# A change to a kernel

A Trainium2 kernel in Tile for eight cores. Each change is traced through the code before it is run; then its result is given, and at the end why.

## The inputs

From the reference program:

~~~python
kernel_name = 'mk_audio_tower_d1_tok_audfeat512_r4_81dd2d'
~~~

The reference program's inputs, by name, type and shape, before any split over the cores:

~~~text
x: bfloat16 [32, 125, 24]
L0_tok_W: bfloat16 [128, 120]
L0_tok_b: bfloat16 [128]
L0_tok_gamma: bfloat16 [128]
L0_tok_beta: bfloat16 [128]
L0_attn_Wq: bfloat16 [128, 128]
L0_attn_bq: bfloat16 [128]
L0_attn_Wk: bfloat16 [128, 128]
L0_attn_bk: bfloat16 [128]
L0_attn_Wv: bfloat16 [128, 128]
L0_attn_bv: bfloat16 [128]
L0_attn_Wo: bfloat16 [128, 128]
L0_attn_bo: bfloat16 [128]
L0_ffn_gate_w: bfloat16 [16, 128]
L0_ffn_re_w1: bfloat16 [16, 128, 512]
L0_ffn_re_b1: bfloat16 [16, 512]
L0_ffn_re_w2: bfloat16 [16, 512, 128]
L0_ffn_re_b2: bfloat16 [16, 128]
L0_ffn_se_w1: bfloat16 [2, 128, 512]
L0_ffn_se_b1: bfloat16 [2, 512]
L0_ffn_se_w2: bfloat16 [2, 512, 128]
L0_ffn_se_b2: bfloat16 [2, 128]
~~~

## The kernel

This version passes the check below.

~~~python
import contextlib
import ml_dtypes
import numpy as np
import concourse.bass as bass
import concourse.tile as tile
from concourse import mybir
from concourse.masks import make_identity
BF = mybir.dt.bfloat16
F32 = mybir.dt.float32
ACTF = mybir.ActivationFunctionType
OP = mybir.AluOpType
AX = mybir.AxisListType
T, NB, NT, H, F, E, SH = 121, 4, 484, 128, 512, 16, 2
PN = 2 * T
NE = E + SH
ALL8 = [list(range(8))]
def input_shard_spec():
    return {"x": (("core_a", "core_b", "hbm"), None, None)}
def _consts():
    p = np.arange(128)
    ident = np.eye(128, dtype=np.float32)
    cols = np.zeros((128, 8), np.float32)
    cols[:, 0] = (p // 16) % 2 == 0
    cols[:, 1] = (p // 16) % 2 == 1
    cols[:, 2] = -(p % 32 == 16).astype(np.float32)
    cols[:, 3] = -(p % 32 == 0).astype(np.float32)
    cols[:, 4] = p == 127
    cols[:, 5] = -0.5 * (p != 127)
    a = np.concatenate([cols, 2 * ident], 1).astype(ml_dtypes.bfloat16)
    blk = (p[:, None] // 16 == p[None, :] // 16).astype(np.float32)
    cen = ident - 1.0 / 128
    cen0 = cen.copy()
    cen0[:, 127] = 0.0
    mean = np.full((128, 128), 1.0 / 128, np.float32)
    b = np.concatenate([blk, cen, cen0, mean], 1).astype(ml_dtypes.bfloat16)
    return a, b
def kernel(tc, ins, outs):
    nc = tc.nc
    V, S, G, PE = nc.vector, nc.scalar, nc.gpsimd, nc.tensor
    out = outs[0]
    ca_np, cb_np = _consts()
    ca_d = nc.inline_tensor(ca_np, name="ca_tab")
    cb_d = nc.inline_tensor(cb_np, name="cb_tab")
    ET = mybir.EngineType
    with contextlib.ExitStack() as st:
        st.enter_context(tc.manual_schedule(engines={ET.PE, ET.Activation, ET.DVE, ET.SP}))
        cp = st.enter_context(tc.sbuf_pool(name="const", bufs=1))
        wp = st.enter_context(tc.sbuf_pool(name="weights", bufs=1))
        idt = cp.tile([128, 128], BF, name="idt")
        make_identity(nc, idt[:])
        idb = idt[:]
        fr = cp.tile([T, NB, 120], BF, name="fr")
        def ldx(i):
            nc.sync.dma_start(out=fr[:, 2 * i : 2 * i + 2, :], in_=bass.AP(ins["x"][:, :, :].tensor, 6000 * i, [[24, T], [3000, 2], [1, 120]]))
        ldx(0)
        wc = cp.tile([128, 120], BF, name="wc")
        nc.scalar.dma_start(out=wc[:], in_=ins["L0_tok_W"][:, :])
        ldx(1)
        ca = cp.tile([128, 136], BF, name="ca")
        idb2 = ca[:, 8:136]
        vecs = cp.tile([128, 8], BF, name="vecs")
        def ldvec(eng, i, k):
            eng.dma_start(out=vecs[:, i : i + 1], in_=ins[k][:].rearrange("(p o) -> p o", o=1))
        ldvec(nc.scalar, 0, "L0_tok_b")
        S.preload_act_table_set("natural_log_exp_and_others")
        for i, k in enumerate(("L0_tok_gamma", "L0_tok_beta", "L0_attn_bq", "L0_attn_bk", "L0_attn_bv", "L0_attn_bo")):
            ldvec(G, i + 1, k)
        cb = cp.tile([128, 512], BF, name="cb")
        nc.sync.dma_start(out=cb[:], in_=cb_d[:, :])
        blk, cen, cen0, onem = (cb[:, 128 * i : 128 * i + 128] for i in range(4))
        wa = cp.tile([128, 4, 128], BF, name="wa")
        for i, k in enumerate("qkvo"):
            nc.sync.dma_start(out=wa[:, i, :], in_=ins["L0_attn_W" + k][:, :])
        nc.sync.dma_start(out=ca[:], in_=ca_d[:, :])
        gw = cp.tile([16, 128], BF, name="gw")
        nc.sync.dma_start(out=gw[:], in_=ins["L0_ffn_gate_w"][:, :])
        w1 = wp.tile([128, NE, F], BF, name="w1")
        w1b = wp.tile([127, NE, F], BF, name="w1b")
        w1p = wp.tile([128, NE, F], BF, name="w1p")
        w2 = wp.tile([128, NE, 4, H], BF, name="w2")
        groups = [("se", 0, 2, 0), ("re", 0, 4, 2), ("re", 4, 8, 6), ("re", 8, 12, 10), ("re", 12, 16, 14)]
        b2 = cp.tile([128, 128], BF, name="b2")
        V.memset(b2[:], 0.0)
        def load_group(pre, lo, hi, s):
            n = hi - lo
            s1 = ins[f"L0_ffn_{pre}_w1"][lo:hi]
            nc.sync.dma_start(out=w1[:, s : s + n, :], in_=s1.rearrange("e p f -> p e f"))
            nc.sync.dma_start(
                out=w1b[:, s : s + n, :],
                in_=bass.AP(s1.tensor, lo * H * F + 127 * F, [[0, 127], [H * F, n], [1, F]]),
            )
            nc.sync.dma_start(out=w1p[127:128, s : s + n, :], in_=ins[f"L0_ffn_{pre}_b1"][lo:hi, :].rearrange("(o e) f -> o e f", o=1))
            nc.sync.dma_start(
                out=w2[:, s : s + n, :, :],
                in_=ins[f"L0_ffn_{pre}_w2"][lo:hi].rearrange("e (p c) h -> p e c h", c=4),
            )
        eps = cp.tile([128, 2], F32, name="eps")
        V.memset(eps[:, 0:1], 1e-5)
        V.memset(eps[:, 1:2], 1e-6)
        nhalf = cp.tile([128, 1], F32, name="nhalf")
        V.memset(nhalf[:], -0.5)
        eps5, eps6 = eps[:, 0:1], eps[:, 1:2]
        PT = cp.tile([128, NB, 8, 128], BF, name="PT")
        V.memset(PT[:, :, :, T:128], 0.0)
        NM = cp.tile([T, NB, 256], BF, name="NM")
        V.memset(NM[:], 0.0)
        vaug = cp.tile([T, NB, 8, 17], BF, name="vaug")
        V.memset(vaug[:], 1.0)
        gbuf = [cp.tile([128, 4, 256], BF, name=f"gb{i}") for i in range(3)]
        for g in gbuf:
            V.memset(g[:, :, PN:256], 0.0)
        p2 = st.enter_context(tc.psum_pool(name="psL2", bufs=2))
        pa = st.enter_context(tc.psum_pool(name="psA", bufs=1))
        pz = st.enter_context(tc.psum_pool(name="psZ", bufs=1))
        ps = contextlib.ExitStack()
        pb = ps.enter_context(tc.psum_pool(name="psB", bufs=2))
        pc = ps.enter_context(tc.psum_pool(name="psC", bufs=2))
        def mm(o, l, r, start=True, stop=True):
            PE.matmul(o, l, r, start=start, stop=stop)
        acc0 = pz.tile([128, 4, 128], F32, tag="z", name="acc0")
        def warm(n, w=512):
            for _ in range(n):
                mm(acc0[:].rearrange("p j h -> p (j h)")[:, 0:w], idb, cb[:, 0:w])
        hv = [slice(PN * i, PN * i + PN) for i in range(2)]
        h = cp.tile([128, NT], F32, name="h")
        st6 = cp.tile([128, 2, 6], F32, name="st6")
        fT = cp.tile([120, NB, T], BF, name="fT")
        wcT = cp.tile([120, 128], BF, name="wcT")
        vf = cp.tile([128, 8], F32, name="vf")
        cf = cp.tile([128, 8], F32, name="cf")
        idf = cp.tile([128, 128], F32, name="idf")
        me, mo, ce, co, e127, lsc = (cf[:, i : i + 1] for i in range(6))
        cg_, cbe_, bq_, bk_, _, bo_ = (vf[:, i : i + 1] for i in range(1, 7))
        fps = [pb.tile([128, 2, 128], BF, tag="s", name="fps") for q in range(2)]
        wps = pc.tile([128, 128], BF, tag="n", name="wps")
        for b in range(2):
            PE.transpose(fps[0][0:120, b, 0:T], fr[:, b, :], idb[0:T, 0:T])
        PE.transpose(wps[0:120, :], wc[:], idb)
        for b in range(2):
            PE.transpose(fps[1][0:120, b, 0:T], fr[:, 2 + b, :], idb[0:T, 0:T])
        V.tensor_copy(fT[:, 0:2, :], fps[0][0:120, :, 0:T])
        V.tensor_copy(wcT[:], wps[0:120, :])
        V.tensor_copy(vf[:, 0:1], vecs[:, 0:1])
        V.tensor_copy(fT[:, 2:4, :], fps[1][0:120, :, 0:T])
        V.tensor_copy(idf[:], idb)
        for q in range(2):
            hps = p2.tile([128, PN], F32, tag="l2", name="hps")
            mm(hps[:], wcT[:], fT[:, 2 * q : 2 * q + 2, :].rearrange("p b t -> p (b t)"))
            S.activation(h[:, hv[q]], hps[:], ACTF.Relu, bias=vf[:, 0:1])
            V.bn_stats(st6[:, q, :], h[:, hv[q]])
        V.tensor_copy(w1[0:1, 0, 0:1], st6[0:1, 1, 0:1])
        stall = cp.tile([128, 8, 12], F32, name="stall")
        with tc.collective(replica_groups=ALL8, shared_outs=[stall[:]], sems=1) as cc:
            (recv,) = cc.sems
            inc = cc.remote_dma_broadcast_einops(stall[:], st6[:].rearrange("p q s -> p (q s)"), remote_sem=recv, repeat="R p f -> S p R f")
            cc.wait_inc(recv, inc, acquire=[stall[:]])
        for g in groups:
            load_group(*g)
        nc.sync.dma_start(out=b2[0:16, :], in_=ins["L0_ffn_re_b2"][:, :])
        nc.sync.dma_start(out=b2[16:18, :], in_=ins["L0_ffn_se_b2"][:, :])
        wT = cp.tile([128, 4, 128], BF, name="wT")
        wTps = pc.tile([128, 4, 128], BF, tag="n", name="wTps")
        for i in range(4):
            PE.transpose(wTps[:, i, :], wa[:, i, :], idb)
        S.activation(wT[:], wTps[:], ACTF.Copy)
        warm(2)
        gwf = cp.tile([16, 128], F32, name="gwf")
        gm = cp.tile([16, 2], F32, name="gm")
        ceng = cp.tile([128, 128], BF, name="ceng")
        cgl = cp.tile([128, 160], BF, name="cgl")
        gwh, gwl = cgl[:, 128:144], cgl[:, 144:160]
        V.tensor_copy(vf[:, 1:3], vecs[:, 1:3])
        V.tensor_scalar(ceng[:], cen, cg_, None, OP.mult)
        V.tensor_copy(cgl[:, 0:128], cen)
        V.tensor_reduce(gm[:, 0:1], gw[:], AX.X, OP.add)
        V.tensor_scalar(gm[:, 1:2], gm[:, 0:1], 1.0 / 128, None, OP.mult)
        V.tensor_scalar(gwf[:], gw[:], gm[:, 1:2], None, OP.subtract)
        bops = pb.tile([128, 2], F32, tag="s", name="bops")
        mm(bops[:, 0:1], wT[:, 3, :], vecs[:, 5:6])
        mm(bops[:, 1:2], cen, vecs[:, 2:3])
        warm(2, 256)
        gps = pb.tile([128, 16], F32, tag="s", name="gps")
        PE.transpose(gps[:], gwf[:], idf[0:16, 0:16])
        warm(3)
        bop = cp.tile([128, 2], F32, name="bop")
        V.tensor_copy(vf[:, 3:7], vecs[:, 3:7])
        V.tensor_copy(bop[:, 1:2], bops[:, 1:2])
        V.tensor_tensor(bop[:, 0:1], bops[:, 0:1], bo_, OP.add)
        mv = cp.tile([128, 2], F32, name="mv")
        V.bn_aggr(mv[:], stall[:].rearrange("p r s -> p (r s)"))
        AB = cp.tile([128, 8], F32, name="AB")
        S.activation(AB[:, 2:3], mv[:, 1:2], ACTF.Ln, bias=eps5)
        S.activation(AB[:, 3:4], AB[:, 2:3], ACTF.Exp, scale=-0.5)
        yb = cp.tile([128, NT], BF, name="yb")
        aT = cp.tile([128, NT], BF, name="aT")
        for p in range(2):
            if p == 0:
                V.tensor_copy(gwh, gps[:])
                V.tensor_tensor(gwl, gps[:], gwh, OP.subtract)
            V.tensor_scalar(yb[:, hv[p]], h[:, hv[p]], mv[:, 0:1], AB[:, 3:4], OP.subtract, OP.mult)
        def norm(srcs, nm, row127, lhs, bias):
            ycs, sqs, y0s, vps, lvs, rss = [], [], [], [], [], []
            for i, src in enumerate(srcs):
                yc = pb.tile([128, PN], F32, tag="s", name="yc")
                mm(yc[:], lhs, src)
                ycs.append(yc)
            for i, src in enumerate(srcs):
                sq = cp.tile([128, PN], BF, name=f"sq{nm}{i}")
                S.activation(sq[:], ycs[i][:], ACTF.Square, **bias)
                sqs.append(sq)
                if row127:
                    y0 = pb.tile([128, PN], F32, tag="s", name="y0")
                    mm(y0[:], cen0, src)
                    y0s.append(y0)
                else:
                    y0s.append(ycs[i])
            warm(1, 256)
            for i in range(len(srcs)):
                vp = pc.tile([128, PN], F32, tag="n", name="vp")
                mm(vp[:], onem, sqs[i][:])
                lv = cp.tile([128, PN], F32, name=f"lv{nm}{i}")
                rs = cp.tile([128, PN], F32, name=f"rs{nm}{i}")
                S.activation(lv[:], vp[:], ACTF.Ln, bias=eps5)
                S.activation(rs[:], lv[:], ACTF.Exp, scale=lsc if row127 else -0.5)
                rss.append(rs)
            return y0s, rss
        y0s, rss = norm([yb[:, hv[p]] for p in range(2)], "a", False, ceng[:], dict(bias=bop[:, 1:2]))
        warm(4)
        V.tensor_tensor(AB[:, 0:1], AB[:, 3:4], cg_, OP.mult)
        V.scalar_tensor_tensor(AB[:, 1:2], mv[:, 0:1], AB[:, 0:1], cbe_, OP.mult, OP.subtract)
        V.tensor_tensor(AB[:, 4:5], bop[:, 0:1], AB[:, 1:2], OP.subtract)
        V.tensor_copy(cf[:], ca[:, 0:8])
        zz = cp.tile([128, 128], BF, name="zz")
        V.memset(zz[:], 0.0)
        W18 = cp.tile([T, 4, 128], BF, name="W18")
        V.memset(W18[:], 0.0)
        V.memset(W18[:, :, 16:18], 0.5)
        xk = cp.tile([T, 2, 128], BF, name="xk")
        V.memset(xk[:], 1.0)
        wTs = cp.tile([128, 4, 128], BF, name="wTs")
        V.memset(wTs[:], 0.0)
        res = [cp.tile([128, n, H], BF, name=f"res{i}") for i, n in enumerate((2, 1, 1))]
        for r_ in res:
            V.memset(r_[:], 0.0)
        def ln1(p):
            V.scalar_tensor_tensor(aT[:, hv[p]], y0s[p][:], bop[:, 1:2], rss[p][:], OP.add, OP.mult)
        yres = cp.tile([128, NT], F32, name="yres")
        kT = cp.tile([128, NT], BF, name="kT")
        qT = cp.tile([128, NT], BF, name="qT")
        ks = cp.tile([128, NT], F32, name="ks")
        kr = cp.tile([128, NT], BF, name="kr")
        qh = cp.tile([128, NT], BF, name="qh")
        km = [cp.tile([128, NT], BF, name=f"km{i}") for i in range(2)]
        qm = [cp.tile([128, NT], BF, name=f"qm{i}") for i in range(2)]
        qa = [cp.tile([128, NT], BF, name=f"qa{i}") for i in range(2)]
        otok = cp.tile([T, NB, 128], BF, name="otok")
        orec = cp.tile([T, NB, 8], F32, name="orec")
        oT = cp.tile([128, NT], BF, name="oT")
        h2 = cp.tile([128, NT], F32, name="h2")
        h2b = cp.tile([128, NT], BF, name="h2b")
        h2l = cp.tile([128, NT], BF, name="h2l")
        xT = cp.tile([128, NT], BF, name="xT")
        kqs = [None, None]
        def kq_mm(p):
            kps = p2.tile([128, PN], F32, tag="l2", name="kps")
            mm(kps[:], wT[:, 1, :], aT[:, hv[p]])
            qps = pb.tile([128, PN], F32, tag="s", name="qps")
            mm(qps[:], wT[:, 0, :], aT[:, hv[p]])
            kqs[p] = (kps, qps)
        def k_relu(p):
            V.tensor_scalar(kT[:, hv[p]], kqs[p][0][:], bk_, 0.0, OP.add, OP.max)
        def ksum(p):
            ksps = pc.tile([128, PN], F32, tag="n", name="ksps")
            mm(ksps[:], blk, kT[:, hv[p]])
            S.activation(qT[:, hv[p]], kqs[p][1][:], ACTF.Relu, bias=bq_)
            S.activation(ks[:, hv[p]], ksps[:], ACTF.Ln, bias=eps6)
            S.activation(kr[:, hv[p]], ks[:, hv[p]], ACTF.Exp, scale=-1.0)
        def km_make(p):
            for i, (m, cc_) in enumerate(((me, ce), (mo, co))):
                V.tensor_scalar(km[i][:, hv[p]], kT[:, hv[p]], m, cc_, OP.mult, OP.add)
        def qm_make(p):
            V.tensor_tensor(qh[:, hv[p]], qT[:, hv[p]], kr[:, hv[p]], OP.mult)
            for i, m in enumerate((me, mo)):
                V.tensor_scalar(qm[i][:, hv[p]], qh[:, hv[p]], m, None, OP.mult)
        ln1(0)
        kq_mm(0)
        k_relu(0)
        ksum(0)
        ln1(1)
        kq_mm(1)
        k_relu(1)
        ksum(1)
        vps = []
        for p in range(2):
            vps.append(p2.tile([128, 2, 128], F32, tag="l2", name="vps"))
            for b in range(2):
                mm(vps[p][0:T, b, :], aT[:, (2 * p + b) * T : (2 * p + b + 1) * T], wT[:, 2, :])
        km_make(0)
        qm_make(0)
        for p in range(2):
            S.activation(vaug[:, 2 * p : 2 * p + 2, :, 0:16], vps[p][0:T, :, :].rearrange("p b (h d) -> p b h d", d=16), ACTF.Copy)
        S.activation(yres[:], h[:], ACTF.Identity, bias=AB[:, 4:5], scale=AB[:, 0:1])
        def scores_mm(p, g):
            sp = (pc if g % 2 else pb).tile([128, 2, 2, 128], F32, tag="n" if g % 2 else "s", name="sp")
            r = slice(32 * g, 32 * g + 32)
            for par in range(2):
                for b in range(2):
                    c = slice((2 * p + b) * T, (2 * p + b + 1) * T)
                    PE.matmul(sp[0:T, b, par, 0:T], qm[par][r, c], kT[r, c], start=True, stop=True, tile_position=(32 * g, 0))
            return sp
        def scores_max(p, g, sp):
            V.tensor_reduce(NM[:, 2 * p : 2 * p + 2, 32 * g + 16 : 32 * g + 129 : 112], sp[0:T, :, :, 0:T], AX.X, OP.max)
        def scores(p, g):
            scores_max(p, g, scores_mm(p, g))
        nmp = [None, None]
        def tmax(p):
            nmp[p] = nmps = pa.tile([128, 2, 2, 128], BF, tag="m", name="nmps")
            for par in range(2):
                for b in range(2):
                    PE.transpose(nmps[:, par, b, 0:T], NM[:, 2 * p + b, par * 128 : par * 128 + 128], idb[0:T, 0:T])
        def addmax(p):
            nmps = nmp[p]
            for par in range(2):
                V.tensor_tensor(
                    qa[par][:, hv[p]].rearrange("p (b t) -> p b t", b=2),
                    nmps[:, par, :, 0:T],
                    qm[par][:, hv[p]].rearrange("p (b t) -> p b t", b=2),
                    OP.add,
                )
        def probs(p, g):
            probs_exp(p, g, probs_mm(p, g))
        def probs_mm(p, g):
            sp = (pa if g == 2 else p2).tile([128, 2, 2, 128], F32, tag="m" if g == 2 else "l2", name="sp2")
            r = slice(32 * g, 32 * g + 32)
            for par in range(2):
                for b in range(2):
                    c = slice((2 * p + b) * T, (2 * p + b + 1) * T)
                    PE.matmul(sp[0:T, b, par, 0:T], km[par][r, c], qa[par][r, c], start=True, stop=True, tile_position=(32 * g, 0))
            return sp
        def probs_exp(p, g, sp):
            S.activation(PT[0:T, 2 * p : 2 * p + 2, 2 * g : 2 * g + 2, 0:T], sp[0:T, :, :, 0:T], ACTF.Exp)
        ops = [None, None]
        def pv(p, g):
            if g == 0:
                ops[p] = (pa if p else pc).tile([128, 2, 8, 17], F32, tag="m" if p else "n", name="ops")
            for hh in (2 * g, 2 * g + 1):
                for b in range(2):
                    mm(ops[p][:, b, hh, :], PT[0:T, 2 * p + b, hh, :], vaug[:, 2 * p + b, hh, :])
        def ao1(p):
            bs = slice(2 * p, 2 * p + 2)
            V.reciprocal(orec[:, bs, :], ops[p][0:T, :, :, 16])
            V.tensor_tensor(
                otok[:, bs, :].rearrange("p b (h d) -> p b h d", d=16),
                ops[p][0:T, :, :, 0:16],
                orec[:, bs, :].unsqueeze(3).to_broadcast([T, 2, 8, 16]),
                OP.mult,
            )
        def ao2a(p):
            otps = (pa if p else pc).tile([128, 2, 128], BF, tag="m" if p else "n", name="otps")
            for b in range(2):
                PE.transpose(otps[:, b, 0:T], otok[:, 2 * p + b, :], idb[0:T, 0:T])
            return otps
        def ao2b(p, otps):
            V.tensor_copy(oT[:, hv[p]].rearrange("c (b t) -> c b t", b=2), otps[:, :, 0:T])
        def ao2(p):
            ao2b(p, ao2a(p))
        wop = [None, None]
        def wop_mm(p):
            wop[p] = (pa if p else pc).tile([128, PN], F32, tag="m" if p else "n", name="wops")
            mm(wop[p][:], wT[:, 3, :], oT[:, hv[p]])
        def h2b_add(p):
            V.tensor_tensor(h2b[:, hv[p]], wop[p][:], yres[:, hv[p]], OP.add)
        def ao3(p):
            wop_mm(p)
            h2b_add(p)
        def h2f1(i, p=1):
            if i == 0:
                V.tensor_tensor(h2[:, hv[p]], wop[p][:], yres[:, hv[p]], OP.add)
            else:
                V.tensor_tensor(h2l[:, hv[p]], h2[:, hv[p]], h2b[:, hv[p]], OP.subtract)
        def h2f(p):
            h2f1(0, p)
            h2f1(1, p)
        def jv(t, p):
            return t[:, hv[p]].rearrange("c (j q) -> c j q" if p else "c (q j) -> c j q", j=2)
        ln = [None, None]
        def ln2b(p):
            y0, rs = ln[p]
            V.scalar_tensor_tensor(
                xT[:, hv[p]].rearrange("c (j q) -> c q j", j=2),
                y0[:].rearrange("c (q j) -> c q j", j=2),
                e127,
                rs[:].rearrange("c (q j) -> c q j", j=2),
                OP.add,
                OP.mult,
            )
        wg = cp.tile([T, 4, 16], F32, name="wg")
        gt = [{n: cp.tile([T, 2, 16], F32, name=f"{n}{p}") for n in ("z", "msk", "th", "den", "ex")} for p in range(2)]
        for p in range(2):
            gt[p]["t8"] = cp.tile([T, 2, 8], F32, name=f"t8{p}")
            gt[p]["sm"] = cp.tile([T, 2], F32, name=f"sm{p}")
            gt[p]["vs"] = cp.tile([T, 4], F32, name=f"vs{p}")
        lgps = [None, None]
        def logits(p):
            lgps[p] = (pa if p else p2).tile([T, 2, 16], F32, tag="m" if p else "l2", name="lgp")
            for j in range(2):
                hb, hl = jv(h2b, p)[:, j, :], jv(h2l, p)[:, j, :]
                mm(lgps[p][:, j, :], hb, gwh, True, False)
                mm(lgps[p][:, j, :], hl, gwh, False, False)
                mm(lgps[p][:, j, :], hb, gwl, False, True)
        def var_tok(p, sq):
            vt = (pa if p else p2).tile([T, 2], F32, tag="m" if p else "l2", name="vt")
            for j in range(2):
                mm(vt[:, j : j + 1], sq[:].rearrange("c (q j) -> c j q", j=2)[:, j, :], onem[:, 0:1])
            return vt
        def bc(ap):
            return ap.to_broadcast([T, 2, 16])
        def gate(p):
            d = gt[p]
            z, msk, th, den, ex, t8, sm, vs = (d[n][:] for n in ("z", "msk", "th", "den", "ex", "t8", "sm", "vs"))
            def mx(j):
                V.max(t8[:, j, :], lgps[p][:, j, :])
            return dict(
                m0=lambda: mx(0),
                m1=lambda: mx(1),
                z1=lambda: V.tensor_tensor(z, lgps[p][:], bc(t8[:, :, 0:1]), OP.subtract),
                msk=lambda: V.tensor_tensor(msk, lgps[p][:], bc(t8[:, :, 3:4]), OP.is_ge),
                zr=lambda: V.tensor_tensor(z, z, bc(vs[:, 2:4].unsqueeze(2)), OP.mult),
                th=lambda: S.activation(th, z, ACTF.Tanh, scale=0.5),
                den=lambda: V.tensor_scalar(den, th, -1.0, 1.0, OP.mult, OP.add),
                rec=lambda: V.reciprocal(den, den),
                ex=lambda: V.scalar_tensor_tensor(ex, th, 1.0, den, OP.add, OP.mult),
                exm=lambda: V.tensor_tensor(ex, ex, msk, OP.mult),
                sm=lambda: V.tensor_reduce(sm, ex, AX.X, OP.add),
                smr=lambda: V.reciprocal(sm, sm),
                z2=lambda: V.scalar_tensor_tensor(z, ex, -1.0, bc(sm.unsqueeze(2)), OP.add, OP.mult),
                wg=lambda: V.tensor_tensor(wg[:, 2 * p : 2 * p + 2, :], ex, bc(sm.unsqueeze(2)), OP.mult),
                w18=lambda: V.tensor_copy(W18[:, 2 * p : 2 * p + 2, 0:16], wg[:, 2 * p : 2 * p + 2, :]),
            )
        g0, g1 = gate(0), gate(1)
        def run(g, names):
            for n in names.split():
                g[n]()
        def zero(p):
            mm(acc0[:, 2 * p : 2 * p + 2, :], zz[:], cb[:, 0:256], True, False)
        def racc(p):
            for j in range(2):
                for t in (h2b, h2l):
                    mm(acc0[0:T, 2 * p + j, :], jv(t, p)[:, j, :], idb2, False, False)
        for g in range(4):
            scores(0, g)
        yrt = cp.tile([T, 2, 128], F32, name="yrt")
        yps = pa.tile([128, 2, 128], F32, tag="m", name="yps")
        for j in range(2):
            PE.transpose(yps[0:T, j, :], jv(yres, 1)[:, j, :], idf[:])
        S.activation(yrt[:], yps[0:T, :, :], ACTF.Copy)
        tmax(0)
        qm_make(1)
        sc = [scores_mm(1, g) for g in range(2)]
        addmax(0)
        scores_max(1, 0, sc[0])
        probs(0, 0)
        scores_max(1, 1, sc[1])
        probs(0, 1)
        probs(0, 2)
        scores(1, 2)
        probs(0, 3)
        scores(1, 3)
        km_make(1)
        for g in range(4):
            pv(0, g)
        ao1(0)
        tmax(1)
        addmax(1)
        otps0 = ao2a(0)
        probs(1, 0)
        ao2b(0, otps0)
        probs(1, 1)
        ao3(0)
        probs(1, 2)
        yc = pb.tile([128, PN], F32, tag="s", name="yc")
        mm(yc[:], cen, h2b[:, hv[0]])
        sp13 = probs_mm(1, 3)
        sq = cp.tile([128, PN], BF, name="sqb0")
        S.activation(sq[:], yc[:], ACTF.Square)
        probs_exp(1, 3, sp13)
        h2f(0)
        vp = pc.tile([128, PN], F32, tag="n", name="vp")
        mm(vp[:], onem, sq[:])
        y0 = pb.tile([128, PN], F32, tag="s", name="y0")
        mm(y0[:], cen0, h2b[:, hv[0]])
        lv = cp.tile([128, PN], F32, name="lvb0")
        rs0 = cp.tile([128, PN], F32, name="rsb0")
        S.activation(lv[:], vp[:], ACTF.Ln, bias=eps5)
        S.activation(rs0[:], lv[:], ACTF.Exp, scale=lsc)
        vt0 = var_tok(0, sq)
        S.activation(gt[0]["vs"][:, 0:2], vt0[:], ACTF.Ln, bias=eps5[0:T, :])
        S.activation(gt[0]["vs"][:, 2:4], gt[0]["vs"][:, 0:2], ACTF.Exp, scale=-0.5)
        logits(0)
        warm(2, 128)
        zero(0)
        racc(0)
        ln[0] = [y0, rs0]
        S.preload_act_table_set("gelu_and_others")
        ln2b(0)
        run(g0, "m0 m1 z1 zr msk")
        g0["th"]()
        for s in range(NE):
            G.tensor_tensor(w1p[0:127, s, :], w1[0:127, s, :], w1b[:, s, :], OP.subtract)
        ps.close()
        p1 = st.enter_context(tc.psum_pool(name="psL1", bufs=2))
        def gate3(p):
            w18ps = pa.tile([128, 2, 128], BF, tag="m", name="w18ps")
            for j in range(2):
                PE.transpose(w18ps[:, j, 0:T], W18[:, 2 * p + j, :], idb[0:T, 0:T])
            V.tensor_copy(wTs[:, 2 * p : 2 * p + 2, 0:T], w18ps[:, :, 0:T])
        acc = [cp.tile([T, 2, 128], F32, name=f"acc{p}") for p in range(2)]
        W = 2
        allr = [cp.tile([128, 8, 2 * H], BF, name="allr0")[:]] + [cp.tile([128 // W, 8, W * H], BF, name=f"allr{i}")[:] for i in (1, 2)]
        ov = out[:, :, :].rearrange("a t h -> (a t h)").rearrange("(r q f) -> q r f", r=8, q=2)
        LAST = 3
        units = [(s, 0, (0, 1)) for s in range(NE)] + [(s, 1, (0, 1)) for s in range(NE - LAST)]
        units += [(s, 1, (j,)) for j in range(2) for s in range(NE - LAST, NE)]
        def l1(u, between=None):
            s, p, js = units[u]
            n = T * len(js)
            c0 = PN * p + T * js[0]
            w1v = w1p[:, s, :].rearrange("k (p c) -> k c p", c=4)
            lp = p1.tile([128, 4, 256], F32, tag="l1", name="lp")
            for c in range(4):
                mm(lp[:, c, 0:n], w1v[:, c, :], xT[:, c0 : c0 + n])
                if between and c == 1:
                    between()
            S.activation(gbuf[u % 3][:, :, 0:n], lp[:, :, 0:n], ACTF.Gelu)
        def l2(u, o, first, last):
            s, p, js = units[u]
            gb = gbuf[u % 3]
            for i in range(len(js)):
                for c in range(4):
                    mm(o[:, i, :], gb[:, c, i * T : i * T + 128], w2[:, s, c, :], first and c == 0, last and c == 3 and (first or i == 1))
        ccs = []
        def finish(i):
            if i == 0:
                ccs.append(st.enter_context(tc.collective(replica_groups=ALL8, shared_outs=allr, sems=3)))
            cc = ccs[0]
            inc = cc.remote_dma_broadcast_einops(
                allr[i],
                res[i][:].rearrange("p j h -> p (j h)"),
                remote_sem=cc.sems[i],
                repeat="R (a w) f -> S a R (w f)" if i else "R p f -> S p R f",
                sizes=dict(w=W) if i else None,
            )
            cc.wait_inc(cc.sems[i], inc, acquire=[allr[i]])
            if i == 0:
                nc.sync.dma_start(out=ov[0].rearrange("r (p f) -> p r f", p=T), in_=allr[0][0:T, :, :])
            else:
                g = T // W
                o = ov[1][:, (i - 1) * T * H : i * T * H]
                nc.sync.dma_start(out=o[:, 0 : g * W * H].rearrange("r (a f) -> a r f", a=g), in_=allr[i][0:g, :, :])
                (nc.sync if i == 1 else nc.scalar).dma_start(out=o[:, g * W * H :].unsqueeze(0), in_=allr[i][g : g + 1, :, 0:H])
        def b2add(p):
            ob = pa.tile([128, 2, 128], F32, tag="m", name="ob")
            for j in range(2):
                mm(ob[:, j, :], wTs[:, 2 * p + j, :], b2[:], True, True)
            V.tensor_tensor(acc[p][:], ob[0:T, :, :], acc[p][:], OP.add)
        sqt = cp.tile([T, 2, 128], BF, name="sqt")
        lg1 = cp.tile([T, 2, 16], F32, name="lg1")
        pair1 = {}
        def p1_wo():
            for j in range(2):
                mm(acc0[0:T, 2 + j, :], jv(oT, 1)[:, j, :], wT[:, 3, :])
        def p1_res():
            V.tensor_tensor(acc[1][:], acc0[0:T, 2:4, :], yrt[:], OP.add)
        def p1_y():
            pair1["y"] = y = pa.tile([T, 2, 160], F32, tag="m", name="y1")
            for j in range(2):
                mm(y[:, j, :], jv(h2b, 1)[:, j, :], cgl[:], True, False)
                mm(y[:, j, 144:160], jv(h2l, 1)[:, j, :], gwh, False, True)
            vs = gt[1]["vs"]
            for j in range(2):
                S.activation(sqt[:, j, :], y[:, j, 0:128], ACTF.Square, scale=128.0**-0.5, accum_out=vs[:, j : j + 1])
            V.tensor_copy(lg1[:], y[:, :, 128:144])
            V.tensor_tensor(lg1[:], y[:, :, 144:160], lg1[:], OP.add)
            lgps[1] = lg1
            run(g1, "m0 m1")
        def p1_var():
            vs = gt[1]["vs"]
            V.tensor_scalar(vs[:, 0:2], vs[:, 0:2], 1e-5, None, OP.add)
            G.tensor_tensor(vs[:, 2:4], vs[:, 0:2], nhalf[0:T, :].to_broadcast([T, 2]), OP.pow)
        def p1_x():
            rst = gt[1]["vs"][:, 2:4]
            V.tensor_tensor(xk[:, :, 0:127], pair1["y"][:, :, 0:127], rst.unsqueeze(2).to_broadcast([T, 2, 127]), OP.mult)
        def p1_xt():
            xps = pa.tile([128, 2, 128], BF, tag="m", name="xps")
            for j in range(2):
                PE.transpose(xps[:, j, 0:T], xk[:, j, :], idb[0:T, 0:T])
            V.tensor_copy(xT[:, hv[1]].rearrange("c (j q) -> c j q", j=2), xps[:, :, 0:T])
        def gate0_end():
            otps1 = ao2a(1)
            run(g0, "ex exm")
            ao2b(1, otps1)
            run(g0, "sm smr wg")
        r1 = lambda names: lambda: run(g1, names)
        wops1 = lambda: wop_mm(1)
        steps = {
            1: lambda: run(g0, "den rec"),
            2: gate0_end,
            6: lambda: (wops1(), h2b_add(1)),
            7: lambda: (p1_wo(), h2f1(0), h2f1(1)),
            8: p1_res,
            9: p1_y,
            10: lambda: (p1_var(), run(g1, "z1 msk"), g0["w18"]()),
            11: p1_x,
            12: r1("zr"),
            13: lambda: (p1_xt(), run(g1, "den rec")),
            14: r1("ex sm"),
            15: lambda: (gate3(0), run(g1, "smr z2")),
            16: r1("den rec"),
            17: lambda: b2add(0),
            18: r1("ex exm"),
            19: r1("sm smr wg"),
            21: r1("w18"),
            23: lambda: gate3(1),
            25: lambda: b2add(1),
        }
        tanh_after = {2: g0, 14: g1, 17: g1}
        def l1x(u, step):
            if u < len(units):
                l1(u, step)
                if u in tanh_after:
                    tanh_after[u]["th"]()
        l1(0)
        l1(1)
        for g in range(4):
            pv(1, g)
        run(g0, "den rec ex sm smr z2")
        ao1(1)
        for u, (s, p, js) in enumerate(units):
            l1x(u + 2, steps.get(u))
            if s < 2 and p == 0:
                l2(u, acc0[:, 0:2, :], False, s == 1)
                if s == 1:
                    V.tensor_scalar(acc[0][:], acc0[0:T, 0:2, :], 0.5, None, OP.mult)
            else:
                o = (pa if u == 4 else p2).tile([128, 2, 128], F32, tag="m" if u == 4 else "l2", name="o")
                l2(u, o, True, True)
                for i, j in enumerate(js):
                    if s < NE - 1:
                        dst = acc[p][:, j, :]
                    else:
                        dst = res[0][0:T, j, :] if p == 0 else res[1 + j][0:T, 0, :]
                    w = 0.5 if s < 2 else wg[:, 2 * p + j, s - 2 : s - 1]
                    V.scalar_tensor_tensor(dst, o[0:T, i, :], w, acc[p][:, j, :], OP.mult, OP.add)
                if s == NE - 1:
                    finish(0 if p == 0 else 1 + js[0])
~~~

## The check

Each version is built for the chip and then run in the instruction-level simulator with its race detector on. The run must end, and the outputs must be finite and agree with the reference within bounds. A version can fail by a data race, a semaphore race, a deadlock, NaN or inf, wrong values, a read of memory that it has not written, or a refusal by the build. The simulator fills memory that was never written with NaN and refuses most reads of bytes that still belong to an earlier tile. Tile gives a tile its slot at its first write; tiles of one tag take their slots in the order in which the code first writes them, while other ready work may be reordered; a deadlock over slots is found when the kernel is built. The race detector takes semaphore waits and drains, with what follows from them, as order. Queue order serves between TensorE's matmuls and transposes, except in the row-tile case below; on another engine it does not order a compute instruction's write after an earlier compute instruction's read, whatever the distance. It also counts as data races, when nothing orders them, two engines on one PSUM bank and 32-partition quadrant, reads included; two matmuls from different row tiles of one tiling mode into one bank and quadrant; and two Pool instructions in which different Q7 cores both read or both write the same 16 partitions, the cores being counted from each operand's start partition. A wait on an engine's compute instruction covers its earlier compute instructions. Most reads of SBUF or PSUM bytes last written under another tensor's name are refused, padding included.

## Change 1, to the kernel above

~~~diff
--- before.py
+++ after.py
@@ -183,14 +183,11 @@
         PE.transpose(gps[:], gwf[:], idf[0:16, 0:16])
         warm(3)
         bop = cp.tile([128, 2], F32, name="bop")
-        V.tensor_copy(vf[:, 3:7], vecs[:, 3:7])
         V.tensor_copy(bop[:, 1:2], bops[:, 1:2])
-        V.tensor_tensor(bop[:, 0:1], bops[:, 0:1], bo_, OP.add)
         mv = cp.tile([128, 2], F32, name="mv")
         V.bn_aggr(mv[:], stall[:].rearrange("p r s -> p (r s)"))
         AB = cp.tile([128, 8], F32, name="AB")
-        S.activation(AB[:, 2:3], mv[:, 1:2], ACTF.Ln, bias=eps5)
-        S.activation(AB[:, 3:4], AB[:, 2:3], ACTF.Exp, scale=-0.5)
+        G.tensor_scalar(AB[:, 3:4], mv[:, 1:2], 1e-5, -0.5, OP.add, OP.pow)
         yb = cp.tile([128, NT], BF, name="yb")
         aT = cp.tile([128, NT], BF, name="aT")
         for p in range(2):
@@ -226,6 +223,8 @@
             return y0s, rss
         y0s, rss = norm([yb[:, hv[p]] for p in range(2)], "a", False, ceng[:], dict(bias=bop[:, 1:2]))
         warm(4)
+        V.tensor_copy(vf[:, 3:7], vecs[:, 3:7])
+        V.tensor_tensor(bop[:, 0:1], bops[:, 0:1], bo_, OP.add)
         V.tensor_tensor(AB[:, 0:1], AB[:, 3:4], cg_, OP.mult)
         V.scalar_tensor_tensor(AB[:, 1:2], mv[:, 0:1], AB[:, 0:1], cbe_, OP.mult, OP.subtract)
         V.tensor_tensor(AB[:, 4:5], bop[:, 0:1], AB[:, 1:2], OP.subtract)
@@ -295,8 +294,8 @@
             vps.append(p2.tile([128, 2, 128], F32, tag="l2", name="vps"))
             for b in range(2):
                 mm(vps[p][0:T, b, :], aT[:, (2 * p + b) * T : (2 * p + b + 1) * T], wT[:, 2, :])
+        qm_make(0)
         km_make(0)
-        qm_make(0)
         for p in range(2):
             S.activation(vaug[:, 2 * p : 2 * p + 2, :, 0:16], vps[p][0:T, :, :].rearrange("p b (h d) -> p b h d", d=16), ACTF.Copy)
         S.activation(yres[:], h[:], ACTF.Identity, bias=AB[:, 4:5], scale=AB[:, 0:1])
@@ -464,8 +463,9 @@
         probs(0, 1)
         probs(0, 2)
         scores(1, 2)
+        sc3 = scores_mm(1, 3)
         probs(0, 3)
-        scores(1, 3)
+        scores_max(1, 3, sc3)
         km_make(1)
         for g in range(4):
             pv(0, g)
~~~

### Trace

1. The hunks in order.
 - (a) The copy `vf[:, 3:7]` and the add into `bop[:, 0:1]` leave their place before `bn_aggr`.
 - (b) ACT's Ln and Exp on `AB[:, 2:3]` and `AB[:, 3:4]` become one `G.tensor_scalar` from `mv[:, 1:2]` to `AB[:, 3:4]`.
 - (c) The two lines of (a) reappear after `norm(...)` and `warm(4)`; this prolongs `bops` (pool psB, tag "s", 2 slots).
 - (d) `qm_make(0)` goes before `km_make(0)`.
 - (e) `scores_mm(1, 3)` (psC, tag "n") goes before `probs(0, 3)` (psL2, tag "l2"); its max stays behind.

2. Readers of `vf[:, 3:7]`. The columns are `bq_`=3, `bk_`=4, `bo_`=6; `cg_` and `cbe_` are columns 1 and 2, filled by the unmoved `V.tensor_copy(vf[:, 1:3], vecs[:, 1:3])`. The first reader of 3:7 is the moved add itself, on the next line; `k_relu` and `ksum` come later. `bop[:, 0:1]` is first read in `V.tensor_tensor(AB[:, 4:5], bop[:, 0:1], ...)`, three DVE instructions after the add. `norm` reads only `bop[:, 1:2]`, which is still written early. Every byte has its writer first.

3. Can prolonging `bops` close a cycle over tag "s"? First writes in order: fps0 slot 0, fps1 slot 1, bops 0, gps 1, yc0 1 (gps is last read before the add), yc1 0, then qps0 and qps1. yc1 therefore needs `bops` released, and the last read of `bops` is now written after yc1. PE stops at yc1 until DVE does that add. DVE's queue up to the add holds `bn_aggr`, `gwh`, `gwl`, yb for p=0 and p=1, then the vf copy and the add.

4. What do those DVE instructions need? `gwh` and `gwl` need gps, a PE transpose before yc0. The yb pair needs h, mv and `AB[:, 3:4]`. The add needs both bops matmuls, also before yc0, and the vecs DMAs. `norm` contains only PE and ACT instructions, and none of its results is an input of the DVE ones up to the add. The chain is PE(bops) → DVE(add) → PE(yc1), without a loop. yc0 waits for gps, last read by `gwl`, earlier still. The PSUM page of the Trainium skill counts reads as bank collisions too; here yc1's write waits on the slot release after the add, and the add's bank is not given to anybody before that.

5. Is the new Pool instruction legal and sourced? Both operands are fp32 SBUF, [128,1], partition start 0; the Trainium skill's GPSIMD page forbids only PSUM, and `mv` and `AB` come from an SBUF pool. `OP.pow` on Pool already runs in `p1_var`, as tensor_tensor; the tensor_scalar form with two immediates is new, and the Trainium skill does not say anything for or against it. Value: (var + 1e-5)^-0.5, which equals exp(-0.5·ln(var+1e-5)). Variance is nonnegative, so the base is positive and no NaN arises.

6. Order around it. `bn_aggr` on DVE → G → yb on DVE are tracked tile dependencies across engines. `AB[:, 2:3]` is no longer written; does anything read it? The later uses are columns 0, 1, 3 and 4, and the activation takes 4:5 and 0:1. No reader exists. Pool neighbours are identity, DMA issue and the `w1p` subtracts, on other bytes; all start at partition 0, so core k keeps its own 16 partitions in each.

7. Hunk (d). `qm_make(0)` reads qT, kr and `me`, `mo`; `V.tensor_copy(cf[:], ca[:, 0:8])` is far earlier. kr for p=0 comes from ksum(0) on ACT, fed by PE's ksps from kT(0). ACT then does ksum(1), whose inputs need k_relu(1), ahead of qm on DVE. vps0 and vps1 take the l2 slots of kps0 and kps1, freed by the k_relu calls already issued. Nothing waits on km before qm.

8. Hunk (e). Tag "n": ksps0, ksps1, sp(0,1), sp(0,3), sp(1,1), sp(1,3), ops0. sp(1,3) takes the slot of sp(0,3), whose max ran before `tmax(0)`. The relative order within "n" is unchanged, and so is that within "l2". `probs(0,3)` has only PE and ACT work, so DVE order stays. Inputs `qm[par]` for p=1 come from `qm_make(1)`, before the first scores of p=1, and kT from k_relu(1).

9. Row tiles in (e): sp(1,2) at row 64 uses psB, sp(1,3) at row 96 uses psC, probs(0,3) at row 96 uses psL2. Three banks, so no two row tiles meet in one. The reused l2 slot of probs(0,0) was read by its Exp before release, which orders that change of row tile.

10. Weighing: the riskiest new access is the late read of `bops`; it closes because DVE reaches `V.tensor_tensor(bop[:, 0:1], bops[:, 0:1], bo_, OP.add)` without needing yc1. A residue remains in the pow form of tensor_scalar on Pool. A pass is expected.

Verdict before the run: it passes the check (chance of passing: 85 in 100).

### Result

The version was refused by the build.

~~~text
AssertionError: tensor_scalar on nc.gpsimd: op0=add and op1=pow must each be one of bypass, add, subtract, mult, max, min, is_equal, is_gt, is_ge, is_le, is_lt, the Pool engine's TENSOR_SCALAR op set (neuron-cc: NCC_IXCG966 "Instruction engine check failed (Pool)"; a bit-vector op pair is a Vector-engine-only form there, NCC_IBIR766). not_equal and the bit-vector ops run on nc.vector.tensor_scalar; divide, pow, mod and abs_max on neither engine's tensor_scalar
~~~

## Trying a fix

The message refuses a `tensor_scalar` on `nc.gpsimd` whose pair is op0=add, op1=pow: pow is outside the listed Pool op set, and it adds that neither engine's `tensor_scalar` takes pow. The only such line is `G.tensor_scalar(AB[:, 3:4], mv[:, 1:2], 1e-5, -0.5, OP.add, OP.pow)`, which change 1 wrote in place of ACT's Ln and Exp. Step 5 left exactly this form open. A repair has to supply (var + 1e-5)^-0.5 without pow in a `tensor_scalar`, and still off ACT. `p1_var` shows the accepted form: a DVE add of 1e-5, then a Pool `tensor_tensor` with `nhalf` and `OP.pow`. `AB[:, 2:3]` is free for the sum, and `nhalf` is set to -0.5 earlier. Moving the old line to DVE would meet the same refusal. No other printed `tensor_scalar` uses pow.

~~~diff
--- before.py
+++ after.py
@@ -188,5 +188,6 @@
         V.bn_aggr(mv[:], stall[:].rearrange("p r s -> p (r s)"))
         AB = cp.tile([128, 8], F32, name="AB")
-        G.tensor_scalar(AB[:, 3:4], mv[:, 1:2], 1e-5, -0.5, OP.add, OP.pow)
+        V.tensor_scalar(AB[:, 2:3], mv[:, 1:2], 1e-5, None, OP.add)
+        G.tensor_tensor(AB[:, 3:4], AB[:, 2:3], nhalf[:], OP.pow)
         yb = cp.tile([128, NT], BF, name="yb")
         aT = cp.tile([128, NT], BF, name="aT")
~~~

Both forms already stand in `p1_var`, so the refusal should be gone. The operands are [128, 1] fp32 in SBUF from partition 0, and the chain `bn_aggr`, add, pow, yb is tracked across DVE and Pool. No space is added. What the refusal may have hidden is the late read of `bops`: yc1 takes its slot before that read in the code, and DVE must reach it without yc1. That order looks sound, but it is the main risk left. Chance of passing: 77 in 100.

The patched version passed the check.

The run confirms that the two-instruction form builds and that the late read of `bops` closes no cycle; the patched version was not run on a chip. The patch cures the fault for the check, and ACT still runs no Ln and Exp for `AB[:, 3:4]`; those in `norm` remain on ACT. It gives up the single fused Pool instruction and puts one more instruction in DVE's queue. The add alone, being in Pool's set, could likely have stayed on Pool. The run tested hunks (a), (c), (d) and (e) only together, not one by one.

## Why change 1 failed

The message states the deciding rule: each op of a Pool `tensor_scalar` must belong to that instruction's own set, whatever another instruction form on Pool accepts. Before change 1, ACT's Ln and Exp computed the value here, and the kernel's one use of pow was the `tensor_tensor` in `p1_var`, so no `tensor_scalar` carried pow.

On a chip. The build refuses this version, so no program exists and nothing reaches a chip.

The trace in hindsight. Step 5 went wrong. It said "`OP.pow` on Pool already runs in `p1_var`, as tensor_tensor; the tensor_scalar form with two immediates is new", and then let the line stand. It also called PSUM the only thing the GPSIMD page forbids, which concerns operand memory and leaves the opcodes open. The printed code gave a warning, not proof: its only pow is `G.tensor_tensor(vs[:, 2:4], vs[:, 0:2], nhalf[0:T, :].to_broadcast([T, 2]), OP.pow)`, preceded by a separate Vector add of 1e-5, with a tile kept just to hold -0.5. Step 10 named this residue yet ranked the `bops` read above it; the patched version passed with that read in place, as steps 3 and 4 argued.

Step 8 omitted `wps`, `wTps` and the two `vp` tiles from the start of tag "n"; its conclusion of unchanged order holds.

To carry over. When a change fuses an op such as pow into a Pool `tensor_scalar`, check each op against that instruction's own op set; the same op running in a Pool `tensor_tensor` does not show that it is allowed there.
